# A change to a kernel

A Trainium2 kernel in raw Bass. Each change is traced through the code before it is run; then its result is given, and at the end why.

## The inputs

From the reference program:

~~~python
kernel_name = 'mk_flamingo_gated_d4_seqx_r8_97fbf6'
~~~

The reference program's inputs, by name, type and shape:

~~~text
x: float32 [2, 512, 128]
ctx_1024: float32 [2, 77, 128]
mask_1x1xSxS2_bk1: bool [1, 1, 512, 77]
mask_BxSx1_ik1: int32 [2, 512, 1]
g_xattn: float32 [4]
g_ffn: float32 [4]
L0_xattn_Wq: float32 [128, 128]
L0_xattn_Wk: float32 [128, 128]
L0_xattn_Wv: float32 [128, 128]
L0_xattn_Wp: float32 [128, 128]
L0_xattn_bp: float32 [128]
L0_xattn_lq1: float32 [4]
L0_xattn_lk1: float32 [4]
L0_xattn_lq2: float32 [4]
L0_xattn_lk2: float32 [4]
L0_xattn_subln_w: float32 [8]
L0_ffn_router_w: float32 [128, 8]
L0_ffn_w1: float32 [8, 128, 512]
L0_ffn_w2: float32 [8, 512, 128]
L1_xattn_Wq: float32 [128, 128]
L1_xattn_bq: float32 [128]
L1_xattn_Wk: float32 [128, 128]
L1_xattn_bk: float32 [128]
L1_xattn_Wv: float32 [128, 128]
L1_xattn_bv: float32 [128]
L1_xattn_Wo: float32 [128, 128]
L1_xattn_bo: float32 [128]
L1_ffn_W_r: float32 [128, 128]
L1_ffn_W_k: float32 [128, 128]
L1_ffn_W_v: float32 [128, 128]
L1_ffn_mu_r: float32 [128]
L1_ffn_mu_k: float32 [128]
L2_xattn_Wq: float32 [128, 128]
L2_xattn_bq: float32 [128]
L2_xattn_Wk: float32 [128, 128]
L2_xattn_bk: float32 [128]
L2_xattn_Wv: float32 [128, 128]
L2_xattn_bv: float32 [128]
L2_xattn_Wo: float32 [128, 128]
L2_xattn_bo: float32 [128]
L2_ffn_router_w: float32 [8, 128]
L2_ffn_router_bias: float32 [8]
L2_ffn_sw1: float32 [128, 256]
L2_ffn_sw3: float32 [128, 256]
L2_ffn_sw2: float32 [256, 128]
L2_ffn_ew1: float32 [8, 128, 128]
L2_ffn_ew2: float32 [8, 128, 128]
L3_xattn_Wq: float32 [128, 128]
L3_xattn_bq: float32 [128]
L3_xattn_Wk: float32 [128, 128]
L3_xattn_bk: float32 [128]
L3_xattn_Wv: float32 [128, 128]
L3_xattn_bv: float32 [128]
L3_xattn_Wo: float32 [128, 128]
L3_xattn_bo: float32 [128]
L3_ffn_mosa_router_w: float32 [128, 8]
L3_ffn_mosa_wqkv: float32 [128, 8, 192]
L3_ffn_mosa_wo: float32 [512, 128]
L3_ffn_dense_wqkv: float32 [128, 8, 192]
L3_ffn_dense_wo: float32 [512, 128]
~~~

## The kernel

This version passes the check below. Parts that the changes do not touch are left out, as marked.

~~~python
from contextlib import ExitStack
import numpy as np
import concourse.bass as bass
from concourse import mybir
F32 = mybir.dt.float32
I32 = mybir.dt.int32
U8 = mybir.dt.uint8
BF16 = mybir.dt.bfloat16
ALU = mybir.AluOpType
ACT = mybir.ActivationFunctionType
AX = mybir.AxisListType
D = 128
B = 2
T = 512
N = B * T
NT = N // 128
TB = T // 128
SK = 77
E = 8
CAP = N // E
F = 512
EPS = 1e-5
BIG = 3.0e38
NEG = -1.0e30
LAMBDA_INIT = 0.8 - 0.6 * float(np.exp(-0.3 * 4))
ATTN = [dict(layer=0, nsub=4, nh=8, scale=0.5),
        dict(layer=2, nsub=2, nh=8, scale=8 ** -0.5),
        dict(layer=3, nsub=2, nh=4, scale=128 ** -0.5)]
for _c in ATTN:
# ... lines 30 to 36 stand in the diff
HEAD0 = ((0, 3), (3, 3), (6, 2))
WIDE0 = 32 * NG
def first_bank(u, half):
    return 3 if (u, half) == (0, 1) else 0
def chunk0(g, c):
    return (c * CUT, min(CUT, GK - c * CUT))
PREFETCHED = (1, 5, 7)
# ... lines 44 to 51 left out
ROT = 32
# ... lines 53 to 58 left out
def tiles_done(n):
    r, i = divmod(n, len(TURNS))
# ... lines 61 to 67 left out
    at = 2 * (RING.index((kind, n)) % 2)
# ... lines 69 to 110 left out
def before(a, name):
    return sum(signals(c)[name] for c in ATTN[1:a])
def columns(*widths):
    at, out = 0, {}
# ... lines 115 to 144 left out
    put("slot0", np.tile(CAP * np.arange(8.0), (128, 8)))
# ... lines 146 to 181 left out
    at = np.arange(T)
# ... lines 183 to 194 left out
def build(nc, A, out):
    with ExitStack() as ctx:
        sems = {}
        def S(name):
            if name not in sems:
                sems[name] = ctx.enter_context(nc.semaphore(name))
            return sems[name]
        def sb(name, shape, dt=F32):
            return ctx.enter_context(nc.sbuf_tensor(name, shape, dt))
        PS = ctx.enter_context(nc.psum_tensor("PS", [128, 8, 512], F32))
# ... lines 205 to 209 left out
        ctxr = sb("ctxr", [128, B, 8 * SK])
        ctxf = ctxr[:].rearrange("p b k -> p (b k)")
        wa = sb("wa", [128, 4, 4, 128])
        wa0, wa1, wa2, wa3 = (wa[:, n] for n in range(4))
# ... lines 214 to 231 left out
        def C(name, p=128):
            lo, hi = CONST[name]
            return cst[0:p, lo:hi]
# ... lines 235 to 243 left out
        ident = C("ident")
# ... lines 245 to 259 left out
        WIDE = [None] + [keys[:, 1024 + 512 * n:1536 + 512 * n].rearrange("p (n f) -> p n f", n=2) for n in range(2)]
# ... lines 261 to 269 left out
        VA = [va8, va8, sb("va16", [128, B, 2, 3, 68])]
# ... lines 271 to 274 left out
        PT = sb("PT", [128, 4, T])
# ... lines 276 to 293 left out
        r8t = sb("r8t", [128, 10, 8])
        ein = PT[:, 2:4].rearrange("p a t -> p (a t)")
# ... lines 296 to 298 left out
        hparts = [htokf.bitcast(BF16)[:, 0:1024], htokf.bitcast(BF16)[:, 1024:2048], den[:, 0].bitcast(BF16)]
        eparts = [eo[:].rearrange("p z f -> p (z f)").bitcast(BF16)[:, 0:256], eo[:].rearrange("p z f -> p (z f)").bitcast(BF16)[:, 256:512],
                  den[:, 3].bitcast(BF16)[:, 0:256]]
        left_h = [den[:, 1 + b] for b in range(B)]
        left_e = [den[:, 3, 256 + 128 * z:384 + 128 * z] for z in range(2)]
        destb = sq[:].rearrange("p b t -> p (b t)")
        gateb = xc[:].rearrange("p b t -> p (b t)")
# ... lines 306 to 309 left out
        rt = sb("rt", [128, 10, 64])
        QK = [wmoe[:, r * 2 * T:(r + 1) * 2 * T].rearrange("p (j t) -> p j t", j=2) for r in range(2)]
        PR = [wmoe[:, (2 + r) * 2 * T:(3 + r) * 2 * T].rearrange("p (z t) -> p z t", z=2) for r in range(2)]
        PTR = [PTB[:, 2 * r:2 * r + 2] for r in range(2)]
        SW = [den[:, 2 * r:2 * r + 2] for r in range(2)]
# ... lines 315 to 330 left out
        spz = [rt[:, 0:8, :].rearrange("p (q a) c -> p q (a c)", q=4),
# ... lines 332 to 341 left out
        head = CONST["tri"][0]
        PART = {"first": ("const", 0, head), "const": ("const", head, CONST["_"]),
                "x0": ("xT", 0, T), "x1": ("xT", T, N)}
        loads = [[("first", cst[:, 0:head]), ("x0", xb[0])],
                 [("x1", xb[1])],
                 [("wa0", wa0), ("ctx", ctxr[:, :, 0:GK]), ("cols", cols[:])],
                 [("const", cst[:, head:])],
                 [("ctx8", ctxr[:, :, GK:]), ("rw0", rw0[:]), ("w1", wmoe[:, 0:E * F]), ("w2", wmoe[:, E * F:2 * E * F])],
# ... lines 350 to 357 stand in the diff
        @block.sync
        def _(sp):
            for n, group in enumerate(loads):
                if n == lot["wm"]:
                    sp.wait_ge(S("x_ready"), 2 * 6)
                if n == lot["ew1"]:
# ... lines 364 to 404 left out
        class Chain:
            def __init__(self, eng, name):
                self.eng, self.name, self.n = eng, name, 0
            def __call__(self, ins):
                self.n += 1
                ins.then_inc(S(self.name), 1)
                self.eng.wait_ge(S(self.name), self.n)
        @block.tensor
        def _(pe):
            def mm(o, l, r, start=True, stop=True):
                return nc.tensor.matmul(o, l, r, start=start, stop=stop, skip_group_check=True)
            def keep_clock(bank, *widths):
                for w in widths:
                    mm(PS[:, bank, 0:w], ident, cst[:, 0:w])
            def ln_centre(i, b):
                if i > 0:
                    pe.wait_ge(S("x_ready"), 2 * i + b - 1)
                else:
                    arrived(pe, *(("first", "x0") if b == 0 else ("x1",)))
                mm(PS[:, centre_bank(i, b), :], C("center"), xb[b]).then_inc(S("ln_centered"), 1)
            def ln_variance(i, b):
                pe.wait_ge(S("ln_act"), 2 * (2 * i + b) + 1)
                for t in range(TB):
                    last = mm(PS[:, spread_bank(i, b), t:t + 1], sq[:, b, t * 128:(t + 1) * 128], C("mean"))
                last.then_inc(S("ln_var"), 1)
            def ln_spread(i, b):
                pe.wait_ge(S("ln_rstd"), 2 * i + b + 1)
                for t in range(TB):
                    last = nc.tensor.transpose(PS[:, spread_bank(i, b), t * 128:(t + 1) * 128],
                                               rstd[:, b, t:t + 1].to_broadcast([128, 128]), ident)
                last.then_inc(S("ln_bcast"), 1)
            def layernorm(i):
                for part in (ln_centre, ln_variance, ln_spread):
                    if part is ln_spread:
                        pe.wait_ge(S("ln_act"), 4 * i + 2)
# ... lines 440 to 461 stand in the diff
                    mm(PS[0:WIDE0, bank, :], wqk0[:, 0, s * WIDE0:(s + 1) * WIDE0], h[u // 4]).then_inc(S("l0_query"), 1)
                def scores(u, half):
                    pe.wait_ge(S("l0_q_placed"), u + 1)
                    at = first_bank(u, half)
                    if u == 1 and half == 0:
                        pe.wait_ge(S("l0_max"), 1)
                    elif u:
                        pe.wait_ge(S("l0_max"), 2 * u + half)
                    b, s = divmod(u, 4)
# ... lines 471 to 476 left out
                def turn_max(u):
                    pe.wait_ge(S("l0_max"), 2 * u + 2)
                    for t in range(TB):
                        last = nc.tensor.transpose(PS[0:WIDE0, 7, t * 128:(t + 1) * 128], mxn[:, t, :], ident)
                    last.then_inc(S("l0_max_turned"), 1)
                def turned_scores(u, c):
                    b, s = divmod(u, 4)
                    for g in range(NG):
                        rows, (c0, m) = slice(32 * g, 32 * g + 32), chunk0(g, c)
                        if u or c:
                            pe.wait_ge(S("l0_exps"), 6 * u + 3 * c + g - 2)
                        mm(PS[0:m, 3 + g, :], KA0[rows, b, s, c0:c0 + m], QA0[rows, u, :]).then_inc(S("l0_turned_scores"), 1)
# ... lines 489 to 519 left out
                for b in range(B):
                    for c in range(2):
                        c0, m = chunk0(0, c)
# ... lines 523 to 593 left out
            def attention(a, i, w):
                c = ATTN[a]
                nsub, nh = c["nsub"], c["nh"]
                chunks = c["chunks"]
# ... lines 598 to 625 left out
                def turn_keys(u, *js):
                    if u == 0 and js[0] == 0:
                        pe.wait_ge(s_("q_placed"), before(a, "q_placed") + nsub * B)
                    for j in js:
# ... lines 630 to 632 left out
                        elif j == 2 and u == 3:
                            pe.wait_ge(s_("y_placed"), before(a, "y_placed") + 1)
                    turned = lambda j, t: nc.tensor.transpose(
                        PS[0:chunks[j][1], TURNED_BANK[a][j], t * 128:(t + 1) * 128],
                        WQS[u % 2][:, t, chunks[j][0]:chunks[j][0] + chunks[j][1]], ident)
                    first = 3 if a == 1 else 2
                    done = before(a, "exps") + (TB if a == 1 else 2) * u
                    pe.wait_ge(s_("exps"), done + (3 if a == 1 else 1))
# ... lines 641 to 643 left out
                    pe.wait_ge(s_("exps"), done + (4 if a == 1 else 2))
# ... lines 645 to 648 left out
                def weigh(u, j):
# ... lines 650 to 653 left out
                    if j == 0 and u > 0:
                        pe.wait_ge(s_("o_taken"), before(a, "o_taken") + u)
# ... lines 656 to 661 left out
                def turn(b):
                    pe.wait_ge(s_("o_taken"), before(a, "o_taken") + nsub * (b + 1))
                    if b == 1:
                        pe.wait_ge(s_("y_placed"), before(a, "y_placed") + 1)
# ... lines 666 to 668 left out
                    last.then_inc(s_("turned"), 1)
                def project(b):
                    pe.wait_ge(s_("att_done"), before(a, "att_done") + b + 1)
# ... lines 672 to 686 left out
                for u in range(len(units)):
# ... lines 688 to 707 left out
                    if units[u][1] == nsub - 1:
# ... lines 709 to 718 left out
                pe.wait_ge(s_("y_placed"), before(a, "y_placed") + B)
            def moe():
                arrived(pe, "rw0")
                for b in range(B):
                    if b == 0:
                        ln_centre(1, 1)
                    else:
                        ln_variance(1, 1)
                        keep_clock(2, 512)
                        ln_spread(1, 1)
                        keep_clock(2, 512)
                    pe.wait_ge(S("ln_h"), 2 + b + 1)
                    for t in range(TB):
                        n = b * TB + t
# ... lines 733 to 765 stand in the diff
                pe.wait_ge(S("moe_bcopied"), 4)
                def up(e):
                    if e >= 2:
                        pe.wait_ge(S("moe_gelu"), e - 1)
                    for f in range(4):
                        last = mm(PS[:, 4 + e % 2, f * 128:(f + 1) * 128], w1[:, e, f * 128:(f + 1) * 128],
                                  ein[:, e * CAP:(e + 1) * CAP])
# ... lines 773 to 781 left out
                def combine(e):
                    pe.wait_ge(S("moe_GT"), e + 1)
                    for n, part in enumerate(eparts):
# ... lines 785 to 892 left out
            def final_layer():
# ... lines 894 to 907 left out
                def values(n, bank):
# ... lines 909 to 916 left out
                def scores(n):
# ... lines 918 to 924 left out
                    at, to = ring_banks("turn", n).start, 0
# ... lines 926 to 1116 left out
        def _(act):
            A_ = nc.scalar.activation
# ... lines 1119 to 1128 left out
            def context(a, kbias, kfunc, obias):
                nsub = ATTN[a]["nsub"]
                s_ = lambda n: S("at_" + n)
                act.wait_ge(s_("keys"), before(a, "keys") + 1)
                act.wait_ge(S("bias_padded"), 16 * 4)
                A_(small[:, 11 + a:12 + a], PS[:, KBANK[a], 400:401], ACT.Identity, bias=V(obias))
                for s in range(nsub):
                    src = PS[:, KBANK[a], s * 154:s * 154 + 154]
                    dst = (kT if a == 1 else KA3)[:, s, :]
                    last = A_(dst, src, kfunc, bias=bias(kbias, s))
                last.then_inc(s_("k_placed"), 1)
            def attention(a, i, qbias):
                c = ATTN[a]
                nsub = c["nsub"]
                s_ = lambda n: S("at_" + n)
                layernorm(i)
                for b in range(B):
                    for s in range(nsub):
                        act.wait_ge(s_("query"), before(a, "query") + nsub * b + s + 1)
# ... lines 1148 to 1150 left out
                chunks = c["chunks"]
                def project(b):
                    act.wait_ge(s_("projected"), before(a, "projected") + b + 1)
                    A_(yb[:, b, :], PS[:, 7, :], ACT.Identity, bias=small[:, 11 + a:12 + a]).then_inc(s_("y_placed"), 1)
# ... lines 1155 to 1159 left out
                def weights(u, t):
                    act.wait_ge(s_("pool_diffs"), TB * u + t + 1)
                    tile = WQS[u % 2][:, t, :]
                    A_(tile, tile, ACT.Exp, scale=c["scale"]).then_inc(s_("exps"), 1)
                def half_weights(u, half):
                    act.wait_ge(s_("diffs"), 2 * u + half + 1)
                    tiles = WQS[u % 2][:, 2 * half:2 * half + 2, 0:c["rows"]]
                    A_(tiles, tiles, ACT.Exp, scale=c["scale"]).then_inc(s_("exps"), 1)
                def copy(u, j):
                    m = chunks[j][1]
                    act.wait_ge(s_("turned_keys"), before(a, "turned_keys") + u * len(chunks) + j + 1)
                    nc.scalar.copy(WK[a][j][0:m, :], PS[0:m, TURNED_BANK[a][j], :]).then_inc(s_("by_act"), 1)
# ... lines 1172 to 1204 left out
            def attention0():
                def place(u, bank):
                    act.wait_ge(S("l0_query"), u + 1)
                    nc.scalar.copy(QA0[:, u, :], PS[0:WIDE0, bank, :]).then_inc(S("l0_q_placed"), 1)
                def weights(u, c):
                    for g in range(NG):
                        m = chunk0(g, c)[1]
                        act.wait_ge(S("l0_turned_scores"), 6 * u + 3 * c + g + 1)
                        A_(P0[3 * c + g][0:m, :], PS[0:m, 3 + g, :], ACT.Exp, scale=0.5).then_inc(S("l0_exps"), 1)
                def root(b):
                    act.wait_ge(S("l0_rms_eps"), b + 1)
                    A_(rmsr[:, b, :, :], rms[:, b, :].rearrange("p (t n) -> p t n", t=TB), ACT.Sqrt).then_inc(S("l0_rms_r"), 1)
                def project(b):
                    act.wait_ge(S("l0_projected"), b + 1)
                    A_(yb[:, b, :], PS[:, 7, :], ACT.Identity, bias=V("bp")).then_inc(S("l0_y_placed"), 1)
# ... lines 1220 to 1222 left out
                def sums(u):
                    act.wait_ge(S("l0_weighed"), u + 1)
                    nc.scalar.copy(oT, PS[0:WIDE0, 6, :]).then_inc(S("l0_o_placed"), 1)
# ... lines 1226 to 1240 left out
            def moe():
                ln_squares(1, 1)
                for b in range(B):
                    act.wait_ge(S("moe_logits"), b + 1)
                    nc.scalar.copy(hparts[0][:, b * T:(b + 1) * T], PS[:, 4 + b, :])
                    nc.scalar.copy(left_h[b], PS[:, 4 + b, :]).then_inc(S("moe_htok"), 1)
# ... lines 1247 to 1259 stand in the diff
                        act.wait_ge(S("moe_down"), e - 1)
                    A_(hid[:, e % 2, :], PS[:, 4 + e % 2, :], ACT.Gelu_apprx_tanh).then_inc(S("moe_gelu"), 1)
            def linear():
                layernorm(2)
                for b in range(B):
                    act.wait_ge(S("lin_num"), b + 1)
                    nc.scalar.copy(yb[:, b, :], PS[:, 2 * b, :]).then_inc(S("lin_numc"), 1)
                for b in range(B):
                    act.wait_ge(S("lin_proj"), b + 1)
                    act.wait_ge(S("lin_att"), b + 1)
                    A_(yb[:, b, :], PS[:, 6 + b, :], ACT.Identity, bias=V("bo1")).then_inc(S("lin_y"), 1)
            def rwkv():
                layernorm(3)
                for b in range(B):
                    act.wait_ge(S("ln_h"), 2 * 3 + b + 1)
                    for mu, dst in ((0, xc), (1, sq)):
                        A_(dst[:, b, :], hp[:, b, 0:T], ACT.Identity, scale=small[:, 6 + mu:7 + mu]).then_inc(S("mix_previous"), 1)
                for b in range(B):
                    act.wait_ge(S("mix_up"), 2 * b + 1)
                    A_(yb[:, b, :], PS[:, 4 + 2 * b, :], ACT.Sigmoid).then_inc(S("mix_act"), 1)
                    act.wait_ge(S("mix_up"), 2 * b + 2)
                    A_(PTB[:, b, :], PS[:, 5 + 2 * b, :], ACT.Relu).then_inc(S("mix_act"), 1)
            def experts():
                ln_squares(5, 1)
                act.wait_ge(S("ex_logits"), 1)
                A_(rt[:, 0, :], PS[:, 6, 0:64], ACT.Sigmoid).then_inc(S("ex_sig"), 1)
# ... lines 1286 to 1293 left out
            def final_layer():
# ... lines 1295 to 1302 left out
                def router(b):
                    act.wait_ge(S("sp_router"), b + 1)
                    nc.scalar.copy(wk[32 * b:32 * b + 8, :], PS[0:8, (7, 5)[b], :]).then_inc(S("sp_work"), 1)
# ... lines 1306 to 1308 left out
                def values(n, k, bank):
                    act.wait_ge(S("d_values"), k + 1)
                    nc.scalar.copy(VD[n], PS[:, bank, :]).then_inc(S("d_v_placed"), 1)
                def exps(n):
                    r, i = divmod(n, 3)
                    to = 0
# ... lines 1315 to 1326 left out
                def turned(n):
                    act.wait_ge(S("d_groups"), n + 1)
                    if n >= 2:
                        act.wait_ge(S("d_weighed"), 2 * (n - 1))
                    width = 128 * sum(t + 1 for t in TURNS[n % 3])
                    nc.scalar.copy(PTR[n % 2][:, :, 0:width], PS[:, 4:6, 0:width]).then_inc(S("d_turned"), 1)
                def take(r):
                    b, q = divmod(r, 4)
                    act.wait_ge(S("d_weighed"), 6 * (r + 1))
                    nc.scalar.copy(AVT[:, b, q, :], PS[:, 6, :]).then_inc(S("d_taken"), 1)
                def sparse(b, s):
                    if s == "angles":
                        act.wait_ge(S("sp_product"), made(b, s))
                        nc.scalar.copy(placed[b], PS[0:PLACED, 7, :]).then_inc(S("sp_taken"), 1)
                    elif s in ("gather", "q", "k", "v", "weights", "sums"):
                        to = {"gather": xg[b], "q": sqk[:, 0, :], "k": sqk[:, 1, :], "v": spv[:, 0, :],
                              "weights": spv[:, 1, :], "sums": spo}[s]
                        act.wait_ge(S("sp_product"), made(b, s))
                        nc.scalar.copy(to, PS[:, 7, :]).then_inc(S("sp_taken"), 1)
                    elif s == "slots":
                        act.wait_ge(S("sp_taken"), made(b, s))
                        A_(sps[:, 0, :], slot[:, 8:16], ACT.Exp, scale=-1.0).then_inc(S("sp_exps"), 1)
                    elif s == "scores":
                        act.wait_ge(S("sp_diff"), 1)
                        A_(spp, sdiff, ACT.Exp, scale=HP ** -0.5).then_inc(S("sp_exps"), 1)
# ... lines 1352 to 1358 left out
                def widened(r):
# ... lines 1360 to 1362 left out
                    nc.scalar.copy(wide.rearrange("p (t z w) -> p t z w", t=TB, z=2),
                                   recd[:].unsqueeze(3).to_broadcast([128, TB, 2, 64])).then_inc(S("d_wide"), 1)
# ... lines 1365 to 1391 left out
                nc.scalar.copy(sdiff, PS[:, 7, :]).then_inc(S("d_taken"), 1)
            arrived(act, "cols")
            A_(tg[:], V("g"), ACT.Tanh).then_inc(S("gates"), 1)
            act.wait_ge(S("lam_dots"), 2)
            A_(small[:, 2:4], small[:, 0:2], ACT.Exp).then_inc(S("gates"), 1)
# ... lines 1397 to 1405 left out
        def _(dve):
# ... lines 1407 to 1418 left out
                    for b in range(B):
                        part(i, b)
            def widen(dst, src, width):
                n = src.shape[2]
                return v.tensor_copy(dst.rearrange("p (t n w) -> p t n w", t=TB, n=n),
                                     src.unsqueeze(3).to_broadcast([128, TB, n, width]))
# ... lines 1425 to 1447 stand in the diff
                nsub, nh = c["nsub"], c["nh"]
                chunks = c["chunks"]
                s_ = lambda n: S("at_" + n)
                layernorm(i)
                units = [(b, s) for b in range(B) for s in range(nsub)]
                def masked(u, t):
# ... lines 1454 to 1457 left out
                    v.tensor_tensor(tile.rearrange("p (g i k) -> p g i k", g=4, k=SK),
                                    PS[:, 0:4, t % 2 * 154:t % 2 * 154 + 154].rearrange("p g (i k) -> p g i k", k=SK),
                                    mbias[:, t, :].unsqueeze(1).unsqueeze(1).to_broadcast([128, 4, 2, SK]),
# ... lines 1461 to 1464 left out
                    link(v.tensor_reduce(m, tile.rearrange("p (h k) -> p h k", k=SK), AX.X, ALU.max))
                    v.tensor_scalar(m, m, 0.5 * NEG, None, ALU.max).then_inc(s_("max_taken"), 1)
                def differences(u):
                    m = mx[:].rearrange("p z n -> p (z n)").rearrange("p (g t) -> p g t", t=TB)
                    src = PS[:, 0:4, 0:TB * SK].rearrange("p g (t k) -> p g t k", k=SK)
                    dve.wait_ge(s_("scores"), before(a, "scores") + u + 1)
                    link(v.tensor_reduce(m, src, AX.X, ALU.max))
                    if u > 1:
                        dve.wait_ge(s_("turned_keys"), before(a, "turned_keys") + len(chunks) * (u - 1))
                    for half in range(2):
                        tiles = slice(2 * half, 2 * half + 2)
                        v.tensor_tensor(WQS[u % 2][:, tiles, 0:c["rows"]].rearrange("p t (g k) -> p t g k", k=SK),
                                        src[:, :, tiles].rearrange("p g t k -> p t g k"),
                                        m[:, :, tiles].rearrange("p g t -> p t g").unsqueeze(3).to_broadcast([128, 2, 4, SK]),
                                        ALU.subtract).then_inc(s_("diffs"), 1)
                def take(u):
                    b, s = units[u]
                    dve.wait_ge(s_("weighed"), before(a, "weighed") + u + 1)
# ... lines 1483 to 1489 left out
                def place(b):
                    dve.wait_ge(s_("turned"), before(a, "turned") + b + 1)
                    v.tensor_copy(att[:, b, :], PS[:, 7, :]).then_inc(s_("att_done"), 1)
                def add(b):
                    dve.wait_ge(s_("y_placed"), before(a, "y_placed") + b + 1)
# ... lines 1495 to 1501 left out
                def copy(u, j):
                    m = chunks[j][1]
                    dve.wait_ge(s_("turned_keys"), before(a, "turned_keys") + u * len(chunks) + j + 1)
                    v.tensor_copy(WK[a][j][0:m, :], PS[0:m, TURNED_BANK[a][j], :]).then_inc(s_("by_dve"), 1)
# ... lines 1506 to 1533 left out
            def attention0():
# ... lines 1535 to 1542 left out
                def values():
                    dve.wait_ge(S("pool_set"), POOL_SET["first"])
                    vm = C("vmask0", CUT).rearrange("p (c f) -> p c f", c=2)
# ... lines 1546 to 1585 left out
                def mean_squares(b):
# ... lines 1587 to 1592 left out
                    v.reciprocal(rms[:, b, :], rms[:, b, :]).then_inc(S("l0_rms_eps"), 1)
# ... lines 1594 to 1632 left out
                        scale(0)
                    elif u == 7:
                        add(0)
                take(NU - 1)
                mean_squares(1)
                ln_eps(1, 0)
                scale(1)
# ... lines 1640 to 1685 stand in the diff
                dve.wait_ge(S("pool_set"), POOL_SET["iota"])
# ... lines 1687 to 1702 stand in the diff
                        dve.wait_ge(S("moe_combined"), e - 1)
                    v.tensor_scalar(GB[:, e % 2, :], destb[:], C("slotid")[:, e:e + 1], None,
                                    ALU.is_equal).then_inc(S("moe_GT"), 1)
                    dve.wait_ge(S("moe_down"), e + 1)
                    hi, mid, lo = (part[:, e % 2 * 128:e % 2 * 128 + 128] for part in eparts)
                    out_, left = PS[:, 6 + e % 2, 0:128], left_e[e % 2]
                    v.tensor_copy(hi, out_).then_inc(S("moe_eo"), 1)
                    dve.wait_ge(S("moe_eo"), 3 * e + 1)
                    link(v.tensor_tensor(left, out_, hi, ALU.subtract))
                    v.tensor_copy(mid, left).then_inc(S("moe_eo"), 1)
                    dve.wait_ge(S("moe_eo"), 3 * e + 2)
                    v.tensor_tensor(lo, left, mid, ALU.subtract).then_inc(S("moe_eo"), 1)
                dve.wait_ge(S("moe_combined"), E)
                for b in range(B):
                    link(v.tensor_tensor(yb[:, b, :], gateb[:, b * T:(b + 1) * T], PS[:, 2 + b, :], ALU.mult))
                    residual(b, 4)
            def linear():
# ... lines 1720 to 1728 left out
                v.tensor_tensor(ksh[:], PS[:, 5, 256:288].rearrange("p (b f) -> p b f", b=B),
                                C("head8").unsqueeze(1).to_broadcast([128, B, 16]), ALU.mult).then_inc(S("lin_features"), 1)
# ... lines 1731 to 1734 left out
                for b in range(B):
# ... lines 1736 to 1738 left out
                    widen(xc[:, b, :], rmsr[:, b, :, :], 8).then_inc(S("lin_rec"), 1)
# ... lines 1740 to 1761 left out
            def experts():
                ln_eps(5, 1)
                ln_scale(5, 1)
                def routing():
# ... lines 1766 to 1782 left out
                    v.tensor_tensor(rt[:, 9, :], rt[:, 4, :], rt[:, 2, :], ALU.add).then_inc(S("ex_comb"), 1)
# ... lines 1784 to 1808 left out
            def final_layer():
                v.memset(wk, 0.0).then_inc(S("sp_marks"), 1)
                def maxima(n):
# ... lines 1812 to 1822 left out
                    to = 0
# ... lines 1824 to 1827 left out
                def rope_queries():
                    first = QK[0][:, 0, :]
# ... lines 1830 to 1874 left out
                def sparse(b, s):
                    def product():
                        dve.wait_ge(S("sp_product"), made(b, s))
                    if s == "columns":
# ... lines 1879 to 1884 left out
                        for t in range(1, TB):
                            ins = v.tensor_tensor(selT[:, 1, t * 16:t * 16 + 16], selT[:, 1, t * 16 - 16:t * 16],
# ... lines 1887 to 1890 left out
                    elif s == "turns":
                        product()
                        for c in range(B):
                            for j in range(2):
                                ins = v.tensor_copy(trig[64 * c:64 * c + ROT, j, :], PS[64 * c + ROT * j:64 * c + ROT * j + ROT, 7, :])
# ... lines 1896 to 1913 left out
                    elif s in ("out0", "out1"):
                        a = int(s[-1])
                        product()
                        for c in range(B):
                            for z in range(2):
                                ins = v.tensor_tensor(
# ... lines 1920 to 1967 left out
            for n in range(2):
                to = wqk0[:, n].rearrange("p (s g r) -> p s g r", s=4, g=NG)
                of = wa0[:, n].rearrange("p (s r) -> p s r", s=4)
                v.tensor_copy(to[:, :, 0:2, 0:12], of[:, :, 0:24].rearrange("p s (g r) -> p s g r", g=2)).then_inc(S("l0_widened"), 1)
                v.tensor_copy(to[:, :, 2, 0:8], of[:, :, 24:32]).then_inc(S("l0_widened"), 1)
            arrived(dve, "cols", "first")
            link(v.tensor_tensor(small[:, 8:12], V("lq1"), V("lk1"), ALU.mult))
            v.tensor_reduce(small[:, 0:1], small[:, 8:12], AX.X, ALU.add).then_inc(S("lam_dots"), 1)
            dve.wait_ge(S("lam_dots"), 1)
            link(v.tensor_tensor(small[:, 8:12], V("lq2"), V("lk2"), ALU.mult))
            v.tensor_reduce(small[:, 1:2], small[:, 8:12], AX.X, ALU.add).then_inc(S("lam_dots"), 1)
# ... lines 1979 to 1996 left out
        def _(pool):
# ... lines 1998 to 2002 left out
            def widen(a):
                arrived(pool, f"wa{ATTN[a]['layer']}")
                pool.wait_ge(S("wide_cleared"), 1)
                for n in range(2):
                    to = WIDE[a][:, n, :].rearrange("p (r w) -> p r w", w=32)
                    last = g.tensor_copy(to[:, :, 0:16], wa[:, a + 1, n, :].rearrange("p (r w) -> p r w", w=16))
                last.then_inc(S("at_wide"), 1)
            def build(b):
                if b == 0:
                    pool.wait_ge(S("at_k_placed"), 1)
                for s in range(ATTN[1]["nsub"]):
                    g.tensor_tensor(KA[1][:, b, s, :].rearrange("p (i k) -> p i k", k=SK),
                                    kT[:, s, b * SK:(b + 1) * SK].unsqueeze(1).to_broadcast([128, 2, SK]),
                                    C("kmaskp").unsqueeze(2).to_broadcast([128, 2, SK]), ALU.mult).then_inc(S("at_k_built"), 1)
            def differences():
                for u in range(B * ATTN[1]["nsub"]):
                    for t in range(TB):
                        tile = WQS[u % 2][:, t, :].rearrange("p (n k) -> p n k", k=SK)
                        pool.wait_ge(S("at_max_taken"), TB * u + t + 1)
                        g.tensor_tensor(tile, tile, mx[:, t % 2, :].unsqueeze(2).to_broadcast([128, 8, SK]),
                                        ALU.subtract).then_inc(S("at_pool_diffs"), 1)
            def final_layer():
                layernorm(7)
                def first_keys():
                    keys_, turned = QK[0][:, 1, :], SW[0][:, 1, :]
# ... lines 2028 to 2031 left out
                    g.tensor_tensor(keys_, keys_, turned, ALU.add).then_inc(S("d_roped"), 1)
                def rope(r):
                    qk, turned = QK[r % 2], SW[r % 2]
                    table = lambda name: C3(name).unsqueeze(1).to_broadcast([128, 2, T])
                    pool.wait_ge(S(f"d_moved_{r % 2}"), 64 * ((r + r % 2) // 2))
                    g.tensor_tensor(turned, turned, table("ropes"), ALU.mult).then_inc(S("d_roped"), 1)
                    g.tensor_tensor(qk, qk, table("ropec"), ALU.mult).then_inc(S("d_roped"), 1)
                    pool.wait_ge(S("d_roped"), 3 * r + 1)
                    g.tensor_tensor(qk, qk, turned, ALU.add).then_inc(S("d_roped"), 1)
                pool.wait_ge(S("pool_set"), POOL_SET["last"])
                first_keys()
                def sparse_rope():
                    turned = trig[:, 2:4]
# ... lines 2045 to 2047 left out
                    g.tensor_tensor(turned, turned, table(1), ALU.mult).then_inc(S("sp_roped"), 1)
                    g.tensor_tensor(sqk, sqk, table(0), ALU.mult).then_inc(S("sp_roped"), 1)
                    pool.wait_ge(S("sp_roped"), 2)
                    g.tensor_tensor(sqk, sqk, turned, ALU.add).then_inc(S("sp_roped"), 1)
# ... lines 2052 to 2061 left out
            arrived(pool, "first")
            for b in range(B):
                for z in range(2):
                    g.tensor_copy(VA0[:, b, z, :, :, 24:27],
                                  C("vone0", CUT).rearrange("p (g c i) -> p g c i", g=NG, c=2)).then_inc(S("pool_set"), 1)
# ... lines 2067 to 2069 left out
            arrived(pool, "const")
            for a, one, nh in ((0, "vone8", 8), (2, "vone16", 4)):
                for b in range(B):
                    for z in range(2):
                        last = g.tensor_copy(VA[a][:, b, z, :, 64:64 + nh], C(one).rearrange("p (c n) -> p c n", n=nh))
                        last.then_inc(S("pool_set"), 1)
            layernorm(1)
# ... lines 2077 to 2085 stand in the diff
            g.tensor_copy(mask3f[:], mask3).then_inc(S("pool_set"), 1)
            layernorm(2)
            layernorm(3)
            pool.wait_ge(S("x_ready"), 2 * 4)
            layernorm(4)
            differences()
            layernorm(5)
# ... lines 2093 to 2103 left out
def layout(i):
    f = np.float32
    A = {}
    A["xT"] = i["x"].reshape(N, D).T
# ... lines 2108 to 2169 left out
~~~

## The check

Each version is built for the chip and then run in the instruction-level simulator with its race detector on. The run must end, and the outputs must be finite and agree with the reference within bounds. A version can fail by a data race, a semaphore race, a deadlock, NaN or inf, wrong values, a read of memory that it has not written, or a refusal by the build. The simulator fills memory that was never written with NaN and refuses most reads of bytes that still belong to an earlier tile.

## Change 1, to the kernel above

~~~diff
--- before.py
+++ after.py
@@ -30,7 +30,8 @@
     _c["rows"] = _c["nh"] * SK
     _c["chunks"] = [(c, min(128, _c["rows"] - c)) for c in range(0, _c["rows"], 128)]
 KBANK = [4, 7, 6]
-VBANK = [(6, 6), (2, 4), (2, 3)]
+VBANK = [(6, 6), (2, 4), (3, 5)]
+VFIRST = [0, 0, 1]
 NG = 3
 GK = 3 * SK
 CUT = 116
@@ -350,8 +351,8 @@
                  [("rows", rows[:]), ("wa1", wa1), ("wf1", wf1[:])],
                  [("wa2", wa2), ("maskq", maskq[:]),
                   ("mask3", mask3)],
+                 [("wa3", wa3)],
                  [("sw13", sw13[:]), ("sw2", sw2[:]), ("ew1", wlate[:, 0:1024]), ("ew2", wlate[:, 1024:2048])],
-                 [("wa3", wa3)],
                  [("const3", cst3[:]), ("wd", wd[:]), ("wod", wod[:]), ("wom", wom[0:64]), ("wom", wom[64:128])],
                  [("wm", wm[:])]]
         lot = {name: n for n, group in enumerate(loads) for name, _ in group}
@@ -440,22 +441,22 @@
                         keep_clock(centre_bank(i, 0), 512, 256)
                     for b in range(B):
                         part(i, b)
-            def context(a, w, vbias):
+            def context_keys(a, w, vbias):
                 c = ATTN[a]
-                nsub, chunks = c["nsub"], c["chunks"]
                 s_ = lambda n: S("at_" + n)
                 arrived(pe, f"wa{c['layer']}", "ctx8")
                 pe.wait_ge(s_("wide"), a)
-                for s in range(nsub):
+                for s in range(c["nsub"]):
                     last = mm(PS[:, KBANK[a], s * 154:s * 154 + 154], WIDE[a][:, 1, s * 128:(s + 1) * 128], ctxr[:, :, 0:SK])
                 if vbias:
                     last = mm(PS[:, KBANK[a], 400:401], w[:, 3, :], V(vbias))
                 last.then_inc(s_("keys"), 1)
-                for b in range(B):
-                    for j, (c0, m) in enumerate(chunks):
-                        o = PS[0:m, VBANK[a][b] + j // 4, (j % 4) * 128:(j % 4) * 128 + 128]
-                        last = mm(o, ctxr[:, b, c0:c0 + m], w[:, 2, :])
-                    last.then_inc(s_("values"), 1)
+            def context_values(a, w, b):
+                for j, (c0, m) in enumerate(ATTN[a]["chunks"]):
+                    k = VFIRST[a] + j
+                    o = PS[0:m, VBANK[a][b] + k // 4, (k % 4) * 128:(k % 4) * 128 + 128]
+                    last = mm(o, ctxr[:, b, c0:c0 + m], w[:, 2, :])
+                last.then_inc(S("at_values"), 1)
             def attention0():
                 def query(u, bank):
                     s = u % 4
@@ -733,33 +734,37 @@
                         nc.tensor.transpose(PS[:, 4 + b, t * 128:(t + 1) * 128], h[b][:, t * 128:(t + 1) * 128], ident)
                         last = mm(PS[:, 6, n * 8:n * 8 + 8], h[b][:, t * 128:(t + 1) * 128], rw0[:, 0:8])
                     last.then_inc(S("moe_logits"), 1)
+                context_keys(1, wa2, "bv2")
                 pe.wait_ge(S("moe_htok"), 2)
-                context(1, wa2, "bv2")
-                pe.wait_ge(S("at_k_placed"), 1)
-                keep_clock(0, 512)
+                context_values(1, wa2, 0)
                 pe.wait_ge(S("moe_choice"), 2)
-                mm(PS[:, 7, 0:64], C("tri"), rt[:, 3, :], stop=False)
-                mm(PS[:, 7, 0:64], C("ones"), rt[:, 4, :], start=False).then_inc(S("moe_cum"), 1)
-                keep_clock(0, 512, 512)
+                mm(PS[:, 0, 0:64], C("tri"), rt[:, 3, :], stop=False)
+                for t in range(1, NT):
+                    last = mm(PS[:, 0, 8 * t:64], C("ones"), rt[:, 3, 0:64 - 8 * t], start=False, stop=(t == NT - 1))
+                last.then_inc(S("moe_cum"), 1)
+                context_values(1, wa2, 1)
+                context_keys(2, wa3, "bv3")
+                for b in range(B):
+                    context_values(2, wa3, b)
+                def turned(row):
+                    for t in range(NT):
+                        last = nc.tensor.transpose(PS[:, 6 + t // 4, (t % 4) * 128:(t % 4) * 128 + 128],
+                                                   r8t[:, row, t:t + 1].to_broadcast([128, 128]), ident)
+                    last.then_inc(S("moe_slots"), 1)
+                pe.wait_ge(S("at_k_placed"), 2)
+                pe.wait_ge(S("moe_choice"), 3)
+                turned(6)
                 for t in range(NT):
                     pe.wait_ge(S("moe_G"), t + 1)
-                    pe.wait_ge(S("moe_parts"), t // TB + 1)
+                    pe.wait_ge(S("moe_parts"), (1, 4)[t // TB])
                     for n, part in enumerate(hparts):
                         for k in range(2):
                             last = mm(PS[:, k, :], part[:, t * 128:(t + 1) * 128], GB[:, t % 2, k * 512:(k + 1) * 512],
                                       start=(t == 0 and n == 0), stop=(t == NT - 1 and n == 2))
                     last.then_inc(S("moe_gathered"), 1)
-                pe.wait_ge(S("at_v_placed"), 2)
-                context(2, wa3, "bv3")
-                pe.wait_ge(S("at_k_placed"), 2)
-                for t in range(NT):
-                    last = nc.tensor.transpose(PS[:, 4 + t // 4, (t % 4) * 128:(t % 4) * 128 + 128],
-                                               r8t[:, 5, t:t + 1].to_broadcast([128, 128]), ident)
-                last.then_inc(S("moe_slots"), 1)
-                for t in range(NT):
-                    last = nc.tensor.transpose(PS[:, 6 + t // 4, (t % 4) * 128:(t % 4) * 128 + 128],
-                                               r8t[:, 6, t:t + 1].to_broadcast([128, 128]), ident)
-                last.then_inc(S("moe_slots"), 1)
+                    if t == 1:
+                        pe.wait_ge(S("moe_bcopied"), 2)
+                        turned(5)
                 arrived(pe, "w1", "w2")
                 pe.wait_ge(S("at_v_placed"), 4)
                 pe.wait_ge(S("moe_ein"), 2)
@@ -1247,13 +1252,16 @@
                 act.wait_ge(S("moe_choice"), 1)
                 A_(rt[:, 2, :], rt[:, 1, :], ACT.Exp).then_inc(S("moe_exp"), 1)
                 context(1, "bk2", ACT.Identity, "bo2")
+                act.wait_ge(S("moe_parts"), 2)
+                nc.scalar.copy(hparts[1][:, T:N], left_h[1]).then_inc(S("moe_parts"), 1)
                 context(2, "bk3", ACT.Tanh, "bo3")
-                act.wait_ge(S("moe_slots"), 1)
-                for k in range(2):
-                    nc.scalar.copy(destb[:, k * 512:(k + 1) * 512], PS[:, 4 + k, :]).then_inc(S("moe_bcopied"), 1)
-                act.wait_ge(S("moe_slots"), 2)
-                for k in range(2):
-                    nc.scalar.copy(gateb[:, k * 512:(k + 1) * 512], PS[:, 6 + k, :]).then_inc(S("moe_bcopied"), 1)
+                for n, to in enumerate((gateb, destb)):
+                    act.wait_ge(S("moe_slots"), n + 1)
+                    for k in range(2):
+                        nc.scalar.copy(to[:, k * 512:(k + 1) * 512], PS[:, 6 + k, :]).then_inc(S("moe_bcopied"), 1)
+                A_(r8t[:, 9, :], r8t[:, 6, :], ACT.Gelu_apprx_tanh)
+                act.wait_ge(S("moe_gathered"), NT)
+                nc.scalar.copy(ein[:, 512:1024], PS[:, 1, :]).then_inc(S("moe_ein"), 1)
                 for e in range(E):
                     act.wait_ge(S("moe_up"), e + 1)
                     if e >= 2:
@@ -1425,23 +1433,22 @@
             def residual(b, gate):
                 v.scalar_tensor_tensor(xb[b], yb[:, b, :], tg[:, gate:gate + 1], xb[b], ALU.mult,
                                        ALU.add).then_inc(S("x_ready"), 1)
-            def context(a):
+            def place_values(a, b, z):
                 c = ATTN[a]
                 nh, chunks = c["nh"], c["chunks"]
                 s_ = lambda n: S("at_" + n)
                 vm = C("vmask8" if nh == 8 else "vmask16").rearrange("p (c f) -> p c f", f=64)
                 full = [j for j, (_, m) in enumerate(chunks) if m == 128]
-                for b in range(B):
-                    dve.wait_ge(s_("values"), before(a, "values") + b + 1)
-                    for z in range(2):
-                        n = len(full)
-                        v.tensor_tensor(VA[a][:, b, z, 0:n, 0:64],
-                                        PS[:, VBANK[a][b], 0:n * 128].rearrange("p (c f) -> p c f", f=128)[:, :, z * 64:z * 64 + 64],
-                                        vm[:, 0:n, :], ALU.mult)
-                        m = chunks[-1][1]
-                        at = (n % 4) * 128 + z * 64
-                        last = v.tensor_tensor(VA[a][0:m, b, z, n, 0:64], PS[0:m, VBANK[a][b] + n // 4, at:at + 64], vm[0:m, n, :],
-                                               ALU.mult)
+                n, first = len(full), VFIRST[a] * 128
+                dve.wait_ge(s_("values"), before(2, "values") + b + 1)
+                v.tensor_tensor(VA[a][:, b, z, 0:n, 0:64],
+                                PS[:, VBANK[a][b], first:first + n * 128].rearrange("p (c f) -> p c f", f=128)[:, :, z * 64:z * 64 + 64],
+                                vm[:, 0:n, :], ALU.mult)
+                m = chunks[-1][1]
+                at = (VFIRST[a] + n) % 4 * 128 + z * 64
+                last = v.tensor_tensor(VA[a][0:m, b, z, n, 0:64], PS[0:m, VBANK[a][b] + (VFIRST[a] + n) // 4, at:at + 64], vm[0:m, n, :],
+                                       ALU.mult)
+                if z == 1:
                     last.then_inc(s_("v_placed"), 1)
             def attention(a, i, layer):
                 c = ATTN[a]
@@ -1640,46 +1647,47 @@
                 ln_scale(1, 0)
                 place(1)
                 add(1)
-            def first_max(vals, out_, tmp, m):
+            def first_max(vals, out_, tmp, m, done=None):
                 v3 = lambda t: t.rearrange("p (t e) -> p t e", e=8)
                 link(v.tensor_reduce(m, v3(vals), AX.X, ALU.max))
                 link(v.tensor_tensor(v3(tmp), v3(vals), m.unsqueeze(2).to_broadcast([128, 8, 8]), ALU.is_equal))
                 link(v.tensor_tensor(tmp, tmp, C("firstw"), ALU.mult))
                 link(v.tensor_reduce(m, v3(tmp), AX.X, ALU.max))
-                link(v.tensor_tensor(v3(out_), v3(tmp), m.unsqueeze(2).to_broadcast([128, 8, 8]), ALU.is_equal))
+                last = v.tensor_tensor(v3(out_), v3(tmp), m.unsqueeze(2).to_broadcast([128, 8, 8]), ALU.is_equal)
+                if done is None:
+                    link(last)
+                else:
+                    last.then_inc(done, 1)
             v3 = lambda t: t.rearrange("p (t e) -> p t e", e=8)
             def moe():
-                def split(b):
+                def less_high(b):
                     dve.wait_ge(S("moe_htok"), b + 1)
+                    return v.tensor_tensor(left_h[b], left_h[b], hparts[0][:, b * T:(b + 1) * T], ALU.subtract)
+                def less_middle(b):
                     at = slice(b * T, (b + 1) * T)
-                    link(v.tensor_tensor(left_h[b], left_h[b], hparts[0][:, at], ALU.subtract))
-                    link(v.tensor_copy(hparts[1][:, at], left_h[b]))
                     v.tensor_tensor(hparts[2][:, at], left_h[b], hparts[1][:, at], ALU.subtract).then_inc(S("moe_parts"), 1)
                 arrived(dve, "const")
                 ln_eps(1, 1)
-                split(0)
+                link(less_high(0))
+                link(v.tensor_copy(hparts[1][:, 0:T], left_h[0]))
+                less_middle(0)
                 ln_scale(1, 1)
                 dve.wait_ge(S("moe_logits"), 2)
                 link(v.tensor_copy(rt[:, 0, :], PS[:, 6, 0:64]))
                 link(v.tensor_reduce(r8t[:, 0, :], v3(rt[:, 0, :]), AX.X, ALU.max))
                 v.tensor_tensor(v3(rt[:, 1, :]), v3(rt[:, 0, :]), r8t[:, 0, :].unsqueeze(2).to_broadcast([128, 8, 8]),
                                 ALU.subtract).then_inc(S("moe_choice"), 1)
-                first_max(rt[:, 0, :], rt[:, 3, :], rt[:, 5, :], r8t[:, 1, :])
-                link(v.memset(rt[:, 4, 0:8], 0.0))
-                for t in range(1, NT):
-                    ins = v.tensor_tensor(rt[:, 4, t * 8:t * 8 + 8], rt[:, 4, t * 8 - 8:t * 8], rt[:, 3, t * 8 - 8:t * 8],
-                                          ALU.add)
-                    if t < NT - 1:
-                        link(ins)
-                ins.then_inc(S("moe_choice"), 1)
+                first_max(rt[:, 0, :], rt[:, 3, :], rt[:, 5, :], r8t[:, 1, :], S("moe_choice"))
+                dve.wait_ge(S("moe_choice"), 2)
+                link(v.tensor_tensor(rt[:, 7, :], C("slot0"), rt[:, 3, :], ALU.mult))
+                link(v.tensor_reduce(r8t[:, 3, :], v3(rt[:, 7, :]), AX.X, ALU.add))
                 dve.wait_ge(S("moe_exp"), 1)
                 link(v.tensor_reduce(r8t[:, 7, :], v3(rt[:, 2, :]), AX.X, ALU.add))
-                link(v.reciprocal(r8t[:, 6, :], r8t[:, 7, :]))
+                v.reciprocal(r8t[:, 6, :], r8t[:, 7, :]).then_inc(S("moe_choice"), 1)
+                less_high(1).then_inc(S("moe_parts"), 1)
                 dve.wait_ge(S("moe_cum"), 1)
-                link(v.tensor_tensor(rt[:, 6, :], PS[:, 7, 0:64], rt[:, 3, :], ALU.mult))
+                link(v.tensor_tensor(rt[:, 6, :], PS[:, 0, 0:64], rt[:, 3, :], ALU.mult))
                 link(v.tensor_reduce(r8t[:, 2, :], v3(rt[:, 6, :]), AX.X, ALU.add))
-                link(v.tensor_tensor(rt[:, 7, :], C("slot0"), rt[:, 3, :], ALU.mult))
-                link(v.tensor_reduce(r8t[:, 3, :], v3(rt[:, 7, :]), AX.X, ALU.add))
                 link(v.tensor_scalar(r8t[:, 4, :], r8t[:, 2, :], float(CAP), 4096.0, ALU.is_gt, ALU.mult))
                 link(v.tensor_tensor(r8t[:, 4, :], r8t[:, 4, :], r8t[:, 3, :], ALU.add))
                 link(v.scalar_tensor_tensor(r8t[:, 5, :], r8t[:, 2, :], -1.0, r8t[:, 4, :], ALU.add, ALU.add))
@@ -1687,16 +1695,18 @@
                 for t in range(NT):
                     if t >= 2:
                         dve.wait_ge(S("moe_gathered"), t - 1)
-                    if t == 2:
-                        split(1)
-                    elif t == 4:
-                        context(1)
                     v.tensor_scalar(GB[:, t % 2, :], pool_iota[:], r8t[:, 5, t:t + 1], None,
                                     ALU.is_equal).then_inc(S("moe_G"), 1)
+                    if t == 1:
+                        for b in range(B):
+                            for z in range(2):
+                                place_values(1, b, z)
+                        dve.wait_ge(S("moe_parts"), 3)
+                        less_middle(1)
+                    elif 3 <= t < 7:
+                        place_values(2, *divmod(t - 3, 2))
                 dve.wait_ge(S("moe_gathered"), NT)
-                for k in range(2):
-                    v.tensor_copy(ein[:, k * 512:(k + 1) * 512], PS[:, k, :]).then_inc(S("moe_ein"), 1)
-                context(2)
+                v.tensor_copy(ein[:, 0:512], PS[:, 0, :]).then_inc(S("moe_ein"), 1)
                 dve.wait_ge(S("moe_bcopied"), 4)
                 for e in range(E):
                     if e >= 2:
@@ -2077,9 +2087,9 @@
             pool.wait_ge(S("x_ready"), 2)
             g.memset(keys[:, 1024:2048], 0.0).then_inc(S("wide_cleared"), 1)
             widen(1)
+            widen(2)
             for b in range(B):
                 build(b)
-            widen(2)
             arrived(pool, "maskq", "mask3")
             pool.wait_ge(S("moe_GT"), 2)
             g.tensor_scalar(mbias[:], maskq[:], NEG, None, ALU.mult).then_inc(S("pool_set"), 1)
~~~

### Trace

1. Hunks in order.
   - `VBANK[2]` moves from (2, 3) to (3, 5), and `VFIRST` is new.
   - The `wa3` load group goes ahead of the `ew1` group.
   - PE `context` splits into `context_keys` and `context_values`.
   - PE `moe` is reordered: bank 0 holds the cumulative counts, `turned(6)` and `turned(5)` both use banks 6 and 7, and the `moe_parts` thresholds become (1, 4).
   - ACT `moe` copies `hparts[1][:, T:N]`, gates before destinations, a scratch Gelu into `r8t[:, 9]`, and half of `ein`.
   - DVE: `place_values`, `first_max(done)`, the split in pieces, a new order in the GB loop.
   - Pool: `widen(2)` before `build`.

2. Value banks. For a=1 there are 616 rows, so chunks are 4×128 and 104. With VFIRST 0, b=0 fills bank 2 and bank 3 columns 0:128; b=1 fills bank 4 and bank 5 columns 0:128. For a=2 there are 308 rows: 128, 128, 52, k=1..3, so bank 3 or bank 5 columns 128:512. Columns are disjoint. Each product uses `start=True` and nothing accumulates there, so clearing bits of the shared bank, which the Trainium skill's PSUM page says leaves the data alone, costs nothing.
   DVE reads match: a=1 tail `at = 0`, bank +1; a=2 `first = 128` over 256 columns, tail at 384, same bank.

3. Can DVE read bank 3 for a=1 while PE writes it for a=2? `dve.wait_ge(s_("values"), before(2, "values") + b + 1)` uses 2 for both layers; the old pass waited at the same base for a=2. PE increments in order (1,0)→1, (1,1)→2, (2,0)→3, (2,1)→4. DVE for b=0 waits 3, for b=1 waits 4. So both layers' writes into banks 3 and 5 are complete before either read; banks 2 and 4 finished sooner. The removed `at_v_placed >= 2` wait protected the old reuse of banks 2 and 3, now absent.

4. Banks 4 to 7 on entry. ACT reads banks 4 and 5 for `moe_htok`; PE waits 2 before any `context_values`. `context_keys(1)` now runs before that wait, but writes bank 7. The layer-0 projection in bank 7 is read before `l0_y_placed`, then `add(1)`, then `x_ready` 2, which `ln_centre(1, 1)` awaits. Layernorm reads end before `ln_h` 4, awaited for b=1. Bank 6 logits are copied by DVE before `moe_choice` 2, and `context_keys(2)` follows that wait.

5. Cumulative counts. `tri` starts columns 0:64 of bank 0; then t=1 adds rt[:,3,0:56] into 8:64, t=4 adds 0:32 into 32:64, t=7 adds 0:8 into 56:64. Tile j receives all tiles before it, which is what the deleted DVE prefix gave. All elements were written by `tri`, so every addition accumulates. DVE reads after `moe_cum`; the gather writes bank 0 only after `moe_G` 1, which follows the linked read.

6. `moe_choice`: difference →1, `first_max` →2, reciprocal →3, all DVE. DVE itself waits 2 before reading rt[:,3]. `turned(6)` waits 3 and `at_k_placed` 2, so `r8t` row 6 is written and ACT has left banks 6 and 7.
   `turned(5)` runs at t=1 after `moe_G` 2, so row 5 exists, and after `moe_bcopied` 2, so both gate copies are out. Destination copies then give 3 and 4; `pe.wait_ge(S("moe_bcopied"), 4)` still stands before the experts. That order closes bank reuse.

7. `moe_parts`: `less_middle(0)` →1; `less_high(1)` →2; ACT waits 2, copies, →3; DVE waits 3, `less_middle(1)` →4. Each mixed-engine increment waits for its predecessor, so no threshold has two meanings. PE needs 1 for t=0..3 and 4 for t=4..7; `hparts[1]` upper half and `hparts[2]` upper half are complete at 4.

8. Is there a cycle? PE needs `at_wide` 2; Pool's `widen(2)` needs `wa3`, loaded sooner now, and its own clear, with no gather dependency. ACT needs `at_keys` 1, `moe_parts` 2, `at_keys` 2: PE issues both keys before `at_k_placed` 2, and DVE reaches `less_high(1)` after `moe_exp`, earlier on ACT. DVE at t=1 waits values 4 (PE before the gather) and parts 3 (ACT before `context(2)`). GB t=2 waits `moe_gathered` 1, available before PE's t=1 wait on `moe_bcopied`. No ring forms.

9. Does `widen(2)` before `build` disturb memory? WIDE[2] is keys 1536:2048, cleared already, separate from WIDE[1]. `KA[1]` cannot overlap it, because the old order built KA[1] and then overwrote WIDE[2]. `KA3` is now written before the gather; its allocation is left out, so overlap with gather buffers cannot be tested here.

10. `gateb` aliases `xc`, `destb` aliases `sq`. Their layernorm uses end by `ln_h` 4, which PE awaited before `moe_logits` 2 and therefore before `moe_slots`. Later reads by DVE wait `moe_bcopied` 4.

11. The end of the gather: ACT copies bank 1 to ein[512:1024], DVE bank 0 to ein[0:512], both after `moe_gathered` 8. Different banks, disjoint bytes. PE waits `moe_ein` 2, which needs both increments. `place_values(2, ...)` at t=3..6 gives (0,0),(0,1),(1,0),(1,1); `v_placed` totals 4, so `at_v_placed` 4 before `up` is met and protects banks 4 and 5 and later 2 and 3.
   The Gelu scratch reads row 6, ordered through `moe_slots` 1, and row 9 lies within the ten rows; no printed read uses it.

12. Load order: only `wa3`'s place changes; `lot` is computed from the list, and wa[:,3] is its own slice. The wait under `ew1` is left out but no longer delays `wa3`.

13. No fault follows from the printed lines. The riskiest access is DVE's read of banks 3 and 5, shared by two layers' values; the `before(2, "values") + b + 1` wait closes it. The unprinted residue is the KA3 placement. The forecast is that the check is passed.

Verdict before the run: it passes the check (chance of passing: 82 in 100).

### Result

The version passed the check. It also gave the right result on a Trainium2 chip.

## Why change 1 passed

A near version failed with a data race:

~~~text
PsumBankConflict: PSUM bank conflict (core 0): DVE READ(PS) and the earlier PE WRITE(PS) both use PSUM bank 3, partitions 0-31, and nothing orders them: the earlier instruction is PE instruction #370 and engine DVE is only synchronized with PE instructions through #360.
Prior Instruction I-727 :  PE Matmult out=[dt.float32@PS_set+1792:[[4096, 128], [1, 128]]] in=[dt.float32@wa_set+1792:[[2048, 128], [1, 128]], dt.float32@ctxr_set+128:[[1232, 128], [1, 128]]] start_tensor_calc=True stop_tensor_calc=True tile_size=(128, 128) tile_position=(0, 0) 
[cut]
~~~

From that version to this one:

~~~diff
--- before.py
+++ after.py
@@ -1441,5 +1441,5 @@
                 full = [j for j, (_, m) in enumerate(chunks) if m == 128]
                 n, first = len(full), VFIRST[a] * 128
-                dve.wait_ge(s_("values"), before(a, "values") + b + 1)
+                dve.wait_ge(s_("values"), before(2, "values") + b + 1)
                 v.tensor_tensor(VA[a][:, b, z, 0:n, 0:64],
                                 PS[:, VBANK[a][b], first:first + n * 128].rearrange("p (c f) -> p c f", f=128)[:, :, z * 64:z * 64 + 64],
~~~

The place most likely to break is bank 3. With `VBANK = [(6, 6), (2, 4), (3, 5)]` the last chunk of layer index 1, b=0, lies in bank 3, columns 0:128. The three chunks of layer index 2, b=0, lie in the same bank, columns 128:512. Bank 5 is shared in the same way for b=1. PE no longer waits for `at_v_placed` 2 between the two layers' values, so DVE must wait until both layers have been written.

`dve.wait_ge(s_("values"), before(2, "values") + b + 1)` does that. The increments run (1,0), (1,1), (2,0), (2,1), so b=0 waits for 3 and b=1 for 4.

The near version has `before(a, "values")`, which for a=1, b=0 waits only for 1. Its message names a PE write at `PS_set+1792`, which is bank 3, column 256, with `wa_set+1792` (the value weights of `wa3`) and `ctxr_set+128`. That is chunk j=1 of layer index 2, b=0. The DVE reader is likely the layer-1, b=0 tail read, since the part of the message shown does not print that instruction.

The rule is the PSUM page's: two engines in one bank and quadrant collide even at disjoint columns. The message applies it.

The trace in hindsight. The forecast was right. Step 3 decided it, with the thresholds 3 and 4 and the order of the `values` increments; step 2 supplied the shared banks.



Step 9 left the placement of `KA3` open, and step 12 rested on the left-out wait under `ew1`; the passing run found no fault from either. The chip run separately gave the right result. No chip run of the near version is shown.

To carry over. When a change lets two matmul groups share a PSUM bank and drops PE's wait for the first group's reader, check that each reader's threshold counts the last write to that bank, even in columns it does not read.
